# A change to a kernel

A Trainium2 kernel in raw Bass. Each change is traced through the code before it is run; then its result is given, and at the end why.

## The inputs

From the reference program:

~~~python
kernel_name = 'mk_perceiver_d2_seqx_r4_91a6d5'
~~~

The reference program's inputs, by name, type and shape:

~~~text
x: float32 [32, 64, 256]
ctx_1024: float32 [32, 1601, 256]
L0_xattn_W: float32 [256, 512]
L0_xattn_b: float32 [256]
L0_attn_Wq: float32 [256, 256]
L0_attn_bq: float32 [256]
L0_attn_Wk: float32 [256, 256]
L0_attn_bk: float32 [256]
L0_attn_Wv: float32 [256, 256]
L0_attn_bv: float32 [256]
L0_attn_Wo: float32 [256, 256]
L0_attn_bo: float32 [256]
L0_attn_slopes: float32 [16]
L0_ffn_w_gate: float32 [8, 256]
L0_ffn_w1: float32 [8, 256, 128]
L0_ffn_w2: float32 [8, 128, 256]
L0_ffn_w3: float32 [8, 256, 128]
L0_ffn_sw1: float32 [256, 256]
L0_ffn_sw2: float32 [256, 256]
L0_ffn_sw3: float32 [256, 256]
L0_ffn_expert_bias: float32 [8]
L1_xattn_Wq: float32 [256, 256]
L1_xattn_bq: float32 [256]
L1_xattn_Wk: float32 [256, 256]
L1_xattn_bk: float32 [256]
L1_xattn_Wv: float32 [256, 256]
L1_xattn_bv: float32 [256]
L1_xattn_Wo: float32 [256, 256]
L1_xattn_bo: float32 [256]
L1_attn_dw_w: float32 [256, 1, 4]
L1_attn_dw_b: float32 [256]
L1_attn_pw_w: float32 [256, 256]
L1_attn_pw_b: float32 [256]
L1_attn_conv_gamma: float32 [256]
L1_attn_gru_gamma: float32 [256]
L1_attn_ff_gamma: float32 [256]
L1_attn_w_hg: float32 [4, 64, 192]
L1_attn_w_out: float32 [4, 96, 64]
L1_attn_w_gate: float32 [256, 682]
L1_attn_w_value: float32 [256, 682]
L1_attn_w_ff_out: float32 [682, 256]
L1_ffn_w1: float32 [1024, 256]
L1_ffn_w2: float32 [256, 1024]
~~~

## The kernel

This version passes the check below. Parts that the changes do not touch are left out, as marked.

~~~python
from contextlib import ExitStack
import concourse.bass as bass
from concourse import mybir
F32 = mybir.dt.float32
BF16 = mybir.dt.bfloat16
ACT = mybir.ActivationFunctionType
ALU = mybir.AluOpType
AX = mybir.AxisListType
P = 128
B, S, D = 32, 64, 256
KEYS = 1601
H, HD = 16, 16
C = D // P
NT = B * S // P
G = 4
NG = NT // G
GT = G * P
LN_EPS = 1e-5
KT = (KEYS + P - 1) // P
KF = KEYS // P
# ... lines 21 to 24 left out
E, EH = 8, 128
# ... lines 26 to 33 left out
class Chain:
    def __init__(self, eng, sem, base=0):
        self.eng, self.sem, self.base, self.n = eng, sem, base, 0
    def __call__(self, ins):
        self.n += 1
        ins.then_inc(self.sem, 1)
    def wait(self, met=None):
        if met:
            hold(self.eng, self.sem, self.base + self.n, met)
        else:
            self.eng.wait_ge(self.sem, self.base + self.n)
def hold(eng, sem, value, passed):
    eng.wait_ge(sem, value)
    eng.sem_inc(passed)
class Space:
    def __init__(self, nc, ctx, tag):
        self.nc, self.ctx, self.tag = nc, ctx, tag
    def sem(self, name):
        return self.ctx.enter_context(self.nc.semaphore(f"{self.tag}_{name}"))
    def sb(self, name, shape, dt=F32):
        return self.ctx.enter_context(self.nc.sbuf_tensor(f"{self.tag}_{name}", shape, dt))
    def ps(self, name, shape, dt=F32):
        return self.ctx.enter_context(self.nc.psum_tensor(f"{self.tag}_{name}", shape, dt))
def phase_context_sums(nc, d, keep):
    with ExitStack() as ctx:
        sp = Space(nc, ctx, "p0")
        NB = 4
        buf = [sp.sb(f"ctx{n}", [P, KT, D]) for n in range(NB)]
# ... lines 62 to 65 left out
        c2 = sp.sb("c2", [B, D])
        sum_ps = sp.ps("sum_ps", [P, C, B])
        c2_ps = sp.ps("c2_ps", [B, D])
        landed = [sp.sem(f"ctx_landed{n}") for n in range(NB)]
        summed = [sp.sem(f"summed{n}") for n in range(NB)]
# ... lines 71 to 78 stand in the diff
                sync.dma_start(keep.x[:, :, :], d["x"].rearrange("(t p) f -> p t f", p=P)).then_inc(keep_in, 16)
                sync.dma_start(keep.ident[:, :], d["ident"]).then_inc(keep_in, 16)
                sync.dma_start(keep.mask[:, :], d["mask"]).then_inc(keep_in, 16)
                sync.dma_start(w2[:, :, :], d["l0w"][:, L0_W.index("xa_w2"), :, :]).then_inc(weights_in, 16)
                sync.dma_start(bias[:, :], d["xa_b"].partition_broadcast(B)).then_inc(weights_in, 16)
# ... lines 84 to 86 left out
                with sync.Fori(0, B // NB) as i:
                    for n in range(NB):
                        sync.wait_ge(reduced[n], i + 1)
                        src = d["ctx"][bass.ds(i * (NB * KEYS) + n * KEYS, KF * P), :]
                        sync.dma_start(buf[n][:, 0:KF, :], src.rearrange("(p t) f -> p t f", p=P)).then_inc(landed[n], 16)
                        tail = d["ctx"][bass.ds(i * (NB * KEYS) + n * KEYS + KF * P, KR), :]
                        sync.dma_start(buf[n][0:KR, KF, :], tail).then_inc(landed[n], 16)
                for buf_, src in keep.l0_loads:
                    sync.dma_start(buf_, src, allow_slow_non_contiguous=True).then_inc(keep.l0_in, 16)
                sync.wait_ge(c2_ready, 1)
                sync.dma_start(d["c2_scratch"], c2[:, :]).then_inc(c2_stored, 16)
# ... lines 98 to 105 stand in the diff
                for n in range(NB):
                    z = pool.memset(buf[n][:, KF, :], 0.0)
                pool.memset(keep.ones[:, :], 1.0)
                z = pool.memset(keep.neg_half[:, :], -0.5)
                z.then_inc(zeroed, 1)
            @block.tensor
            def _(pe):
                pe.wait_ge(zeroed, 1)
                with pe.Fori(0, B // NB) as i:
# ... lines 115 to 124 left out
                mm.then_inc(c2_mm, 1)
            @block.vector
            def _(dve):
                for n in (NB - 2, NB - 1):
                    dve.sem_inc(summed[n], 1)
                with dve.Fori(0, B // NB) as i:
                    for n in range(NB):
                        hold(dve, landed[n], i * 32 + 32, passed)
                        hold(dve, summed[(n - 2) % NB], i + 1, passed)
# ... lines 134 to 138 left out
                dve.wait_ge(c2_mm, 1)
                dve.wait_ge(weights_in, 32)
                dve.scalar_tensor_tensor(out=c2[:, :], in0=c2_ps[:, :], scalar=1.0 / KEYS, in1=bias[:, :],
                                         op0=ALU.mult, op1=ALU.add).then_inc(c2_ready, 1)
class LayerNorm:
    def __init__(self, sp, keep, per, met):
        self.met = met
        self.per, self.keep = per, keep
# ... lines 147 to 149 left out
        self.stats_ready, self.rstd_ready, self.norm_ready, self.turned, self.nT_ready, self.pool_eps = (
            sp.sem(n) for n in ("ln_stats_ready", "ln_rstd_ready", "ln_norm_ready", "ln_turned", "ln_nT_ready", "ln_eps"))
    def at(self, i, k):
        return i * self.per + (k + 1)
    def dve(self, dve, chain, i, k, x, out):
        for j in range(G):
            chain(dve.bn_stats(self.stats[:, j, :], x(j)))
        chain.wait(self.met)
        for j in range(G):
            last = dve.bn_aggr(self.mv[:, j, :], self.stats[:, j, :])
        last.then_inc(self.stats_ready, 1)
        dve.wait_ge(self.rstd_ready, self.at(i, k))
        for j in range(G):
            last = dve.tensor_scalar(out(j), x(j), self.mv[:, j, 0:1], self.rstd[:, j:j + 1], ALU.subtract, ALU.mult)
        last.then_inc(self.norm_ready, 1)
    def pool(self, pool, i, k):
        hold(pool, self.stats_ready, self.at(i, k), self.met)
        pool.tensor_scalar(self.rstd[:, :], self.mv[:, :, 1], LN_EPS, None, ALU.add).then_inc(self.pool_eps, 1)
        pool.wait_ge(self.pool_eps, self.at(i, k))
        pool.tensor_tensor(self.rstd[:, :], self.rstd[:, :], self.keep.neg_half[:, 0:G], ALU.pow)\
            .then_inc(self.rstd_ready, 1)
def phase_layer0(nc, d, keep):
    with ExitStack() as ctx:
        sp = Space(nc, ctx, "p1")
        W, wg, bq, bk, bv, bo, dist, slopes = keep.l0
# ... lines 175 to 177 left out
        nb = sp.sb("n", [P, G, D])
        nT = sp.sb("nT", [P, C, GT])
        bdq = sp.sb("bdq", [P, C, GT // S, 2, S])
        kT = sp.sb("kT", [P, C, GT])
        V = sp.sb("V", [P, G, D])
# ... lines 183 to 191 left out
        A = sp.ps("A", [P, 4, 512])
        Q = sp.ps("Q", [P, 4, 512])
        Y = A[:, 2:4, :]
        (prep_done, x_biased, y_ready, y_used, q_ready, k_ready, q_evac, k_evac, s_ready, s_used,
         shifted, exp_ready, p_ready, pt_turned, pt_ready, o_ready, o0_ready, oT_ready, hh_ready, th_ready,
         hT_ready, lg_ready, lg_used, dve_self, prep_self, first_kept) = (sp.sem(n) for n in (
             "prep_done", "x_biased", "y_ready", "y_used", "q_ready", "k_ready", "q_evac", "k_evac",
             "s_ready", "s_used", "shifted", "exp_ready", "p_ready", "pt_turned", "pt_ready", "o_ready", "o0_ready",
             "oT_ready", "hh_ready", "th_ready", "hT_ready", "lg_ready", "lg_used", "dve_self", "prep_self", "first_kept"))
        n_in = len(keep.l0_loads)
        met = keep.passed
        ln = LayerNorm(sp, keep, 3, met)
        def xt(i, j):
# ... lines 205 to 216 stand in the diff
                    ln.pool(pool, i, 1)
                    hold(pool, ln.norm_ready, ln.at(i, 1), met)
                    pool.tensor_tensor(group(keep.x, i), group(keep.x, i),
                                       bo[:, :].unsqueeze(1).to_broadcast([P, G, D]), ALU.add).then_inc(x_biased, 1)
# ... lines 221 to 230 stand in the diff
                    turn(0)
                    turn(1)
# ... lines 233 to 241 stand in the diff
                    for h in range(2):
                        act.wait_ge(pt_turned, 2 * i + h + 1)
                        act.activation(PT[:, 0, :, :].rearrange("p (c j) q -> p c (j q)", c=2), A[:, 0:2, :], ACT.Copy)\
                            .then_inc(pt_ready, 1)
                        act.wait_ge(o_ready, 2 * i + h + 1)
                        act.wait_ge(oT_ready, 2 * i + h + 1)
                        act.activation(O0[:, :, :, :].rearrange("p a g q -> p (a g) q"), Q[:, 2 * h:2 * h + 2, :].rearrange("p a (g e q) -> p (a g) e q", e=2, q=S)[:, :, 0, :],
                                       ACT.Copy, scale=keep.mask[:, 0:1]).then_inc(o0_ready, 1)
# ... lines 250 to 267 stand in the diff
                        for j in range(G):
                            for c in range(C):
                                mm = pe.matmul(Y[:, j // 2, (j % 2) * D:(j % 2 + 1) * D], src(c, j), w[:, c, :],
                                               start=(c == 0), stop=(c == C - 1))
                        mm.then_inc(y_ready, 1)
                    def columns(out, w):
                        for m in range(C):
                            for c in range(C):
                                mm = pe.matmul(out[:, m, :], w[:, c, m * P:(m + 1) * P], nT[:, c, :],
                                               start=(c == 0), stop=(c == C - 1))
# ... lines 278 to 284 stand in the diff
                    columns(Q[:, 0:2, :], W["wq"]).then_inc(q_ready, 1)
                    columns(Q[:, 2:4, :], W["wk"]).then_inc(k_ready, 1)
                    rows(tok, W["wv"], 1)
                    pe.wait_ge(q_evac, i + 1)
                    pe.wait_ge(k_evac, i + 1)
                    for h in range(2):
                        pe.wait_ge(s_used, 2 * i + h + 1)
                        for c in range(C):
                            for b in range(4):
                                for j in range(4):
                                    r, t0 = slice(32 * j, 32 * j + 32), (4 * h + b) * S
                                    mm = pe.matmul(Q[:, j, (4 * c + b) * S:(4 * c + b + 1) * S],
                                                   bdq[r, c, 4 * h + b, :, :].rearrange("p e q -> p (e q)"), kT[r, c, t0:t0 + S],
# ... lines 298 to 301 left out
                    for h in range(2):
                        pe.wait_ge(p_ready, 2 * i + h + 1)
                        for t in range(2):
                            for c in range(C):
                                for j in range(4):
                                    mm = pe.transpose(A[:, 2 * t + c, j * P:(j + 1) * P],
                                                      SA[h][:, j, 4 * c + 2 * t:4 * c + 2 * t + 2, :], keep.ident[:, :])
                        mm.then_inc(pt_turned, 1)
                        hold(pe, pt_ready, 4 * i + 2 * h + 2, met)
                        for t in range(2):
                            for c in range(C):
                                for e in range(2):
                                    for j in range(4):
                                        r = slice(S * e, S * e + S)
                                        mm = pe.matmul(Q[32 * j:32 * j + 32, 2 * h + e, (2 * t + c) * P:(2 * t + c + 1) * P],
# ... lines 317 to 321 left out
                    turn(2)
                    columns(Q[:, 0:2, :], W["sw1"])
                    columns(Q[:, 2:4, :], W["sw3"]).then_inc(hh_ready, 1)
                    for j in range(G):
                        for c in range(C):
                            mm = pe.matmul(A[:, 0, j * E:(j + 1) * E], tok(c, j), wg[:, c, :],
                                           start=(c == 0), stop=(c == C - 1))
                    mm.then_inc(lg_ready, 1)
# ... lines 330 to 339 stand in the diff
                    for par in range(2):
                        prep(dve.tensor_tensor(bqm[:, c, par:par + 1], bq[:, c:c + 1], keep.mask[:, 2 + par:3 + par], ALU.mult))
                prep(dve.tensor_tensor(alibi[:, :, :], dist[:, :].unsqueeze(1).to_broadcast([P, 8, S]),
                                       slopes[:, :].unsqueeze(2).to_broadcast([P, 8, S]), ALU.mult))
# ... lines 344 to 369 stand in the diff
                    for h in range(2):
                        sa = SA[h][:, :, :, :].rearrange("p j g k -> p (j g) k")
                        dve.wait_ge(s_ready, 2 * i + h + 1)
                        for c in range(C):
                            ins = dve.tensor_tensor(
                                SA[h][:, :, 4 * c:4 * c + 4, :], Q[:, :, 4 * c * S:(4 * c + 4) * S].rearrange("p j (b k) -> p j b k", b=4),
                                alibi[:, 4 * c:4 * c + 4, :].unsqueeze(2).to_broadcast([P, 4, 4, S]), ALU.add)
                        ins.then_inc(s_used, 1)
# ... lines 378 to 391 left out
                    for h in range(2):
                        dve.wait_ge(pt_turned, 2 * i + h + 1)
                        dve.tensor_copy(PT[:, 1, :, :].rearrange("p (c j) q -> p c (j q)", c=2), A[:, 2:4, :])\
                            .then_inc(pt_ready, 1)
                        dve.wait_ge(o0_ready, 2 * i + h + 1)
                        for e in range(2):
                            ins = dve.scalar_tensor_tensor(
                                out=oT[:, h, :, e, :], in0=Q[:, 2 * h + e, :].rearrange("p (g a q) -> p g a q", a=2, q=S)[:, :, 1, :],
                                scalar=keep.mask[:, 1:2], in1=O0[:, e, :, :], op0=ALU.mult, op1=ALU.add)
                        ins.then_inc(oT_ready, 1)
# ... lines 402 to 407 stand in the diff
                    ch.wait()
                    dve.scalar_tensor_tensor(out=hT[:, :, :], in0=u[:, :, :], scalar=0.5, in1=Q[:, 2:4, :],
                                             op0=ALU.mult, op1=ALU.mult).then_inc(hT_ready, 1)
# ... lines 411 to 417 stand in the diff
        GE = E * E
        w13 = sp.sb("w13", [P, C, E, D])
        w2 = sp.sb("w2", [P, E, D])
        ebias = sp.sb("ebias", [P, E])
        pair = sp.sb("pair", [P, NT, 2])
# ... lines 423 to 454 left out
        (in_, shifted, exped, cnt_ready, tot_mm, first_mm, first_ready, tab_mm, tab_ready, table_in, onew_ready,
         one_ready, turned, oneT_ready, hh_ready, th_ready, hid_ready, sT_mm, sT_ready, out_mm, dve_self) = (
             sp.sem(n) for n in (
                 "in", "shifted", "exped", "cnt_ready", "tot_mm", "first_mm", "first_ready", "tab_mm", "tab_ready",
                 "table_in", "onew_ready", "one_ready", "turned", "oneT_ready", "hh_ready", "th_ready", "hid_ready",
                 "sT_mm", "sT_ready", "out_mm", "dve_self"))
        wsum_in, wsum_ready, wsum_mm = (sp.sem(n) for n in ("wsum_in", "wsum_ready", "wsum_mm"))
# ... lines 462 to 467 left out
        with nc.Block() as block:
# ... lines 469 to 495 left out
            def _(pe):
# ... lines 497 to 509 left out
                def turn(q):
                    if q >= 2:
                        pe.wait_ge(oneT_ready, q - 1)
                    for t in range(4):
                        mm = pe.transpose(X[q % 2][:, t, :], onew[:, 4 * q + t, :, :, :].rearrange("p s g e -> p (s g e)"),
                                          keep.ident[:, :])
                    mm.then_inc(turned, 1)
# ... lines 517 to 546 left out
            def _(dve):
# ... lines 548 to 598 left out
                for s in range(2):
                    last = dve.tensor_tensor(onew[:, :, s, :, :].rearrange("p t g e -> p t (g e)"),
# ... lines 601 to 603 left out
                def evac(q):
                    dve.wait_ge(turned, q + 1)
# ... lines 606 to 640 left out
def phase_queries(nc, d, keep):
    with ExitStack() as ctx:
        sp = Space(nc, ctx, "pq")
        wq, bq, bq4, bo = sp.sb("wq", [P, C, D]), sp.sb("bq", [P, C]), sp.sb("bq4", [P, C]), sp.sb("bo", [P, D])
        nb = sp.sb("n", [P, G, D])
        nT = sp.sb("nT", [P, C, GT])
        A, Q = sp.ps("A", [P, C, GT]), sp.ps("Q", [P, C, GT])
        passed = keep.passed
        in_, bias_ready, q_ready, q_evac, x_biased, dve_self = (sp.sem(n) for n in (
            "in", "bias_ready", "q_ready", "q_evac", "x_biased", "dve_self"))
        ln = LayerNorm(sp, keep, 1, passed)
        def xt(i, j):
            return keep.x.rearrange("p t f -> p (t f)")[:, bass.ds(i * (G * D) + j * D, D)]
        with nc.Block() as block:
# ... lines 655 to 668 left out
            def _(act):
                act.wait_ge(bias_ready, 1)
                with act.Fori(0, NG) as i:
                    act.wait_ge(ln.turned, ln.at(i, 0))
                    act.activation(nT[:, 0, :], A[:, 0, :], ACT.Copy).then_inc(ln.nT_ready, 1)
# ... lines 674 to 677 left out
                    last.then_inc(q_evac, 1)
            @block.tensor
            def _(pe):
                pe.wait_ge(in_, 48)
                with pe.Fori(0, NG) as i:
                    pe.wait_ge(ln.norm_ready, ln.at(i, 0))
# ... lines 684 to 686 left out
                    mm.then_inc(ln.turned, 1)
                    pe.wait_ge(ln.nT_ready, 2 * ln.at(i, 0))
                    pe.wait_ge(q_evac, i + 1)
# ... lines 690 to 694 left out
            def _(dve):
                dve.sem_inc(q_evac, 1)
                dve.wait_ge(in_, 48)
                dve.tensor_scalar(bq4[:, :], bq[:, :], HD ** -0.5, None, ALU.mult).then_inc(bias_ready, 1)
                PER = 4
                with dve.Fori(0, NG) as i:
                    ch = Chain(dve, dve_self, i * PER)
                    ln.dve(dve, ch, i, 0, lambda j: xt(i, j), lambda j: nb[:, j, :])
                    dve.wait_ge(ln.turned, ln.at(i, 0))
                    dve.tensor_copy(nT[:, 1, :], A[:, 1, :]).then_inc(ln.nT_ready, 1)
                    assert ch.n == PER
def phase_context_attention(nc, d, keep):
    with ExitStack() as ctx:
        sp = Space(nc, ctx, "p3")
# ... lines 709 to 713 left out
        NPR = 3
        W = {n: sp.sb(f"w_{n}", [P, C, D]) for n in ("wk", "wv", "wo")}
        bk, bv = sp.sb("bk", [P, C]), sp.sb("bv", [P, D])
# ... lines 717 to 724 left out
        V = [sp.sb(f"V{s}", [P, KT, D]) for s in range(2)]
# ... lines 726 to 740 left out
        O = sp.ps("O", [P, C, P])
        RY = sp.ps("RY", [P, 512])
        R, Y = RY[:, 0:C * S].rearrange("p (c q) -> p c q", c=C), RY[:, C * S:C * S + D]
        landed, turned, k1_ready, split, pool_self = (sp.sem(n) for n in (
            "rows_landed", "rows_turned", "k1_ready", "split", "pool_self"))
        stacked = [sp.sem(f"stacked{c}") for c in range(C)]
        passed = keep.passed
        (in_, cleared, m_filled, m_used, bd_ready, bd_free, s_filled, s_used, max_ready, exp_ready, t_filled, t_used,
         o_ready, o_used, spread_ready, r_ready, oT_ready, y_ready, y_used, dve_self) = (sp.sem(n) for n in (
# ... lines 750 to 753 left out
        NQ = len(KCH)
# ... lines 755 to 757 left out
        def turn(g):
            return [("turn", g, c) for c in range(C)]
# ... lines 760 to 772 left out
        def load(sync, batch):
            src = d["ctx"][bass.ds(batch * KEYS, KF * P), :]
            sync.dma_start(rows[:, 0:KF, :], src.rearrange("(p t) f -> p t f", p=P)).then_inc(landed, 16)
            sync.dma_start(rows[0:KR, KF, :], d["ctx"][bass.ds(batch * KEYS + KF * P, KR), :]).then_inc(landed, 16)
# ... lines 777 to 786 left out
        def fill(pe, f, s, batch):
# ... lines 788 to 790 left out
            if kind == "turn":
# ... lines 792 to 797 left out
                if f == LAST_TURN:
                    pe.wait_ge(m_filled, F + 1)
                    pe.sem_inc(turned, 1)
# ... lines 801 to 816 left out
        def drain(dve, f, s, batch):
# ... lines 818 to 820 left out
            if kind == "turn":
                n = (min(4 * a + 4, KT) - 4 * a) * P
                ins = dve.tensor_copy(rowsT[:, b, 4 * a * P:4 * a * P + n], bank[:, 0:n])
            elif kind == "key":
# ... lines 825 to 828 left out
                ins = dve.scalar_tensor_tensor(out=rest[a % 2][:, 0:kn], in0=bank[:, 0:kn], scalar=bk[:, b:b + 1],
                                               in1=parts[b][0][:, k0:k0 + kn], op0=ALU.add, op1=ALU.subtract)
            else:
                n = min(2 * a + 2, KT) - 2 * a
                ins = dve.tensor_tensor(V[s][:, 2 * a:2 * a + n, :], bank[:, 0:n * D].rearrange("p (t f) -> p t f", t=n),
                                        bv[:, :].unsqueeze(1).to_broadcast([P, n, D]), ALU.add)
            ins.then_inc(m_used, 1)
        def first_part(act, f, s, batch, earlier=True):
# ... lines 837 to 843 left out
            act.activation(parts[b][0][:, k0:k0 + kn], M[(s + f) % 2][:, 0:kn], ACT.Identity, bias=bk[:, b:b + 1]).then_inc(k1_ready, 1)
# ... lines 845 to 858 left out
        with nc.Block() as block:
            @block.sync
            def _(sync):
                for n in W:
                    sync.dma_start(W[n][:, :, :], d["l1w"][:, L1_W.index(n), :, :]).then_inc(in_, 16)
                sync.dma_start(bk[:, :], d["l1bk"]).then_inc(in_, 16)
# ... lines 865 to 869 left out
                sync.wait_ge(turned, 1)
# ... lines 871 to 873 left out
                def body(i, last):
                    for s in range(2):
                        if not last:
                            hold(sync, turned, 2 * i + s + 2, passed)
                            load(sync, 2 * i + s + 2)
                        if not (last and s == 1):
                            for c in range(C):
                                hold(sync, s_filled, NQ * (16 * i + 8 * s + UC * (c + 1)), passed)
                                stack_keys(sync, 2 * i + s + 1, c)
                pairs_of_batches(sync, body)
            @block.gpsimd
            def _(pool):
# ... lines 886 to 895 left out
                def queries(ch, i, s):
# ... lines 897 to 905 left out
                    for j in range(UC):
                        r = slice(32 * j, 32 * j + 32)
                        for k, slots in enumerate(((0, 0, 0, 1), (2, 1))):
                            for to, part in enumerate(slots):
                                ins = pool.tensor_tensor(qs[s][32 * to:32 * to + 32, k, :, j, :, :],
# ... lines 911 to 920 left out
                PER = 2 * (5 + C * NQ)
                def body(i, last):
                    ch = Chain(pool, pool_self, i * PER + start.n)
                    queries(ch, i, 1)
                    parts_of(ch, 2 * i + 1)
                    if not last:
                        queries(ch, i + 1, 0)
                        parts_of(ch, 2 * i + 2)
                        assert ch.n == PER, ch.n
                pairs_of_batches(pool, body)
            @block.tensor
            def _(pe):
# ... lines 933 to 971 left out
                def body(i, last):
# ... lines 973 to 1013 left out
            def _(act):
# ... lines 1015 to 1024 left out
                def turned_out(i, s, u, which=range(NQ)):
                    g = 16 * i + 8 * s + u
                    for n in which:
                        w = (min(4 * n + 4, KT) - 4 * n) * P
                        act.wait_ge(t_filled, NQ * g + n + 1)
                        act.activation(probT[u % UC][:, 4 * n * P:4 * n * P + w], T[n % 2][:, 0:w], ACT.Copy).then_inc(t_used, 1)
                def body(i, last):
                    for s in range(2):
                        def prepared(k, m):
                            for f in list(slot(k))[m]:
                                if not (last and s == 1):
                                    first_part(act, f, 1 - s, 2 * i + s + 1)
                        for u in range(U):
                            prepared(u, slice(0, 1))
                            if u:
                                turned_out(i, s, u - 1, range(NQ - 2))
                            prepared(u, slice(1, 2))
                            exps(i, s, u)
                            if u:
                                turned_out(i, s, u - 1, range(NQ - 2, NQ))
                            prepared(u, slice(2, None))
                        prepared(U, slice(0, 1))
                        turned_out(i, s, U - 1, range(NQ - 2))
                        prepared(U, slice(1, None))
                        turned_out(i, s, U - 1, range(NQ - 2, NQ))
                        prepared(U + 1, slice(None))
                pairs_of_batches(act, body)
            @block.vector
            def _(dve):
# ... lines 1054 to 1062 left out
                PER = 4
                def body(i, last):
                    ch = Chain(dve, dve_self, i * PER)
                    for s in range(2):
                        def prepared(k, m=slice(None)):
                            for f in list(slot(k))[m]:
                                if not (last and s == 1):
                                    drain(dve, f, 1 - s, 2 * i + s + 1)
                        for u in range(U):
                            g = 16 * i + 8 * s + u
                            for n, (k0, kn) in enumerate(KCH):
                                hold(dve, s_filled, NQ * g + n + 1, passed)
                                ins = dve.tensor_tensor_reduce(prob[u % NPR][:, k0:k0 + kn], Sc[n % 2][:, 0:kn], zeros[:, 0:kn], 1.0, -3.0e38,
                                                               ALU.add, ALU.max, mx[u % NPR][:, n:n + 1])
                                ins.then_inc(s_used, 1)
                            dve.wait_ge(s_used, NQ * (g + 1) + 2)
                            dve.tensor_reduce(nmx[u % NPR][:, :], mx[u % NPR][:, :], AX.X, ALU.max, negate=True).then_inc(max_ready, 1)
                            prepared(u)
                        prepared(U)
                        dve.wait_ge(exp_ready, 16 * i + 8 * (s + 1))
                        ch(dve.reciprocal(rsum[:, :], sums[s][:, :]))
                        ch.wait()
                        dve.tensor_tensor(spreadr[:, :, :], rsum[:, :].unsqueeze(2).to_broadcast([P, U, 2 * HD]),
                                          maskd[:, :].unsqueeze(1).to_broadcast([P, U, 2 * HD]), ALU.mult).then_inc(spread_ready, 1)
                        prepared(U + 1, slice(0, 1))
                        dve.wait_ge(o_ready, 2 * (2 * i + s) + 2)
                        ch(dve.tensor_scalar(o0[:, :, :], O[:, :, 0:S], keep.mask[:, 0:1], None, ALU.mult))
                        ch.wait()
                        ins = dve.scalar_tensor_tensor(out=o1[:, :, :], in0=O[:, :, S:P], scalar=keep.mask[:, 1:2], in1=o0[:, :, :],
                                                       op0=ALU.mult, op1=ALU.add)
                        ins.then_inc(o_used, 1)
                        dve.wait_ge(o_used, 2 * i + s + 2)
                        dve.wait_ge(r_ready, 2 * i + s + 1)
                        dve.tensor_tensor(oT[:, :, s * S:(s + 1) * S], R, o1[:, :, :], ALU.mult).then_inc(oT_ready, 1)
                        prepared(U + 1, slice(1, None))
                    hold(dve, y_ready, i + 1, passed)
                    xi = keep.x.rearrange("p t f -> p (t f)")
                    xi = xi[:, i * D:(i + 1) * D] if last else xi[:, bass.ds(i * D, D)]
                    dve.tensor_tensor(xi, Y, xi, ALU.add).then_inc(y_used, 1)
                    assert ch.n == PER, ch.n
                pairs_of_batches(dve, body)
def phase_layer1(nc, d, keep):
    with ExitStack() as ctx:
        sp = Space(nc, ctx, "p4")
        NB = GT // S
# ... lines 1108 to 1124 left out
        nT = sp.sb("nT", [P, C, GT])
# ... lines 1126 to 1139 left out
        A, Q = sp.ps("A", [P, 4, 512]), sp.ps("Q", [P, 4, 512])
        Y = A[:, 2:4, :]
        passed = keep.passed
        (small_in, in_, cleared, prep, sq_ready, floor_ready, rs_ready, rb_ready, turned, nT_ready, cv_ready, y_biased,
         x_joined, y_ready, y_used, hg_ready, tanh_ready, z_ready, h_ready, ff_filled, tf_ready, ff_ready, xq_ready, xq_turned,
         xqT_ready, up_ready, gelu_ready, hq_ready, hq_turned, hqT_ready, dve_self, pool_self) = (sp.sem(n) for n in (
# ... lines 1146 to 1149 left out
        ln = LayerNorm(sp, keep, 2, passed)
# ... lines 1151 to 1156 left out
        def xt(i, j):
            return keep.x.rearrange("p t f -> p (t f)")[:, bass.ds(i * (G * D) + j * D, D)]
        def xg(i):
            return keep.x[:, bass.ds(i * G, G), :]
        def groups(eng, body):
            with eng.Fori(0, NG - 1) as i:
                body(i, False)
            body(NG - 1, True)
# ... lines 1165 to 1167 left out
        with nc.Block() as block:
            @block.sync
            def _(sync):
                for t, src in ((dw, d["dw"]), (dwb, d["dwb"]), (gam, d["gam"])):
                    sync.dma_start(full(t), src).then_inc(small_in, 16)
                for t, src in loads:
                    sync.dma_start(full(t), src).then_inc(in_, 16)
            @block.gpsimd
            def _(pool):
                pool.memset(uT[:, :, :, 0:K - 1], 0.0)
                pool.tensor_copy(identb[:, :], keep.ident[:, :]).then_inc(cleared, 1)
# ... lines 1179 to 1183 left out
                def start(ch, i):
                    rms(ch, i, 0)
                    hold(pool, rb_ready, 3 * i + 1, passed)
                    pool.tensor_tensor(first[:, :, :], first[:, :, :], pwb[:, :].unsqueeze(1).to_broadcast([P, G, D]), ALU.add)\
                        .then_inc(y_biased, 1)
                ln.pool(pool, 0, 0)
                begin = Chain(pool, pool_self)
                pool.wait_ge(in_, n_in)
                start(begin, 0)
                def body(i, last):
                    ch = Chain(pool, pool_self, i * 3 + begin.n)
                    rms(ch, i, 1)
                    for r in range(2):
                        hold(pool, tanh_ready, 2 * i + r + 1, passed)
                        pool.tensor_scalar(z[r][:, :, :], tg[r][:, :, :], 0.5, 0.5, ALU.mult, ALU.add).then_inc(z_ready, 1)
                    rms(ch, i, 2)
                    hold(pool, rb_ready, 3 * i + 3, passed)
                    pool.tensor_tensor(y[:, :, :], y[:, :, :], xg(i), ALU.add).then_inc(x_joined, 1)
                    if not last:
                        ln.pool(pool, i, START)
                        start(ch, i + 1)
                        assert ch.n == 3
                    ln.pool(pool, i, own(last))
                groups(pool, body)
            @block.scalar
            def _(act):
                act.wait_ge(prep, 1)
                def start(i):
                    act.wait_ge(turned, 3 * i + 1)
                    act.activation(uT[:, 0, :, K - 1:], A[:, 0, :].rearrange("p (b l) -> p b l", l=S), ACT.Copy).then_inc(nT_ready, 1)
                start(0)
                def body(i, last):
                    act.wait_ge(turned, 3 * i + 2)
                    act.activation(nT[:, 0, :], A[:, 0, :], ACT.Copy, scale=gam[:, 1, 0:1]).then_inc(nT_ready, 1)
                    for r in range(2):
                        src = (Q, A)[r]
                        act.wait_ge(hg_ready, 2 * i + r + 1)
                        act.activation(tg[r][:, :, :], src[:, 2:4, :], ACT.Tanh, scale=0.5)
                        act.activation(thid[r][:, :, :], src[:, 0:2, :], ACT.Tanh, scale=0.5).then_inc(tanh_ready, 1)
                    act.wait_ge(turned, 3 * i + 3)
                    act.activation(nT[:, 0, :], A[:, 0, :], ACT.Copy, scale=gam[:, 2, 0:1]).then_inc(nT_ready, 1)
                    for f in range(FC):
                        act.wait_ge(ff_filled, FC * i + f + 1)
                        act.activation(tf[f % 2][:, :], Q[:, 2 * (f % 2), :], ACT.Tanh, scale=0.5).then_inc(tf_ready, 1)
                    if not last:
                        start(i + 1)
                    def turned_hidden(j):
                        act.wait_ge(hq_turned, G * i + j + 1)
                        act.activation(hqT[j % 2][:, :, :].rearrange("p c t -> p (c t)"), A[:, 1, :].bitcast(BF16), ACT.Copy).then_inc(hqT_ready, 1)
                    for j in range(G):
                        act.wait_ge(up_ready, G * i + j + 1)
                        act.activation(hb[j % 2][:, :], Q[:, 2 * (j % 2):2 * (j % 2) + 2, :], ACT.Gelu, scale=gs[:, j:j + 1])\
                           .then_inc(gelu_ready, 1)
                        if j:
                            turned_hidden(j - 1)
                    turned_hidden(G - 1)
                groups(act, body)
            @block.tensor
            def _(pe):
                def turn(i, k):
                    pe.wait_ge(rb_ready, 3 * i + k + 1)
                    for c in range(C):
                        for j in range(G):
                            mm = pe.transpose(A[:, c, j * P:(j + 1) * P], rb[:, j, c * P:(c + 1) * P], keep.ident[:, :])
                    mm.then_inc(turned, 1)
                turn(0, 0)
                pe.wait_ge(in_, n_in)
                def body(i, last):
# ... lines 1252 to 1259 left out
                    pe.wait_ge(nT_ready, 6 * i + 4)
# ... lines 1261 to 1274 left out
                    pe.wait_ge(nT_ready, 6 * i + 6)
# ... lines 1276 to 1292 left out
                    if not last:
                        pe.wait_ge(nT_ready, 6 * i + 8)
# ... lines 1295 to 1326 left out
            def _(dve):
# ... lines 1328 to 1345 left out
                def convolve(ch, i):
                    dve.wait_ge(turned, 3 * i + 1)
                    dve.tensor_copy(uT[:, 1, :, K - 1:], A[:, 1, :].rearrange("p (b l) -> p b l", l=S)).then_inc(nT_ready, 1)
                    dve.wait_ge(nT_ready, 6 * i + 2)
# ... lines 1350 to 1352 left out
                    for k in range(1, K):
                        ch.wait()
                        for c in range(C):
                            ins = dve.scalar_tensor_tensor(out=cvv[:, c, :, :], in0=uT[:, c, :, k:k + S], scalar=dw[:, c, k:k + 1],
# ... lines 1357 to 1359 left out
                    ins.then_inc(cv_ready, 1)
                ln.dve(dve, pc, 0, 0, lambda j: xt(0, j), lambda j: first[:, j, :])
                dve.wait_ge(ln.norm_ready, 1)
# ... lines 1363 to 1365 left out
                PER = 66
                def body(i, last):
# ... lines 1368 to 1378 left out
                    dve.wait_ge(turned, 3 * i + 2)
                    dve.tensor_scalar(nT[:, 1, :], A[:, 1, :], gam[:, 1, 1:2], None, ALU.mult).then_inc(nT_ready, 1)
                    for r in range(2):
                        src = (Q, A)[r]
# ... lines 1383 to 1396 left out
                    dve.wait_ge(turned, 3 * i + 3)
                    dve.tensor_scalar(nT[:, 1, :], A[:, 1, :], gam[:, 2, 1:2], None, ALU.mult).then_inc(nT_ready, 1)
                    for f in range(FC):
# ... lines 1400 to 1404 left out
                        if f == 1 and not last:
                            ln.dve(dve, ch, i, START, lambda j: xt(i + 1, j), lambda j: first[:, j, :])
                        if f == 3 and not last:
                            hold(dve, ln.norm_ready, ln.at(i, START), passed)
# ... lines 1409 to 1414 left out
                    hold(dve, dve_self, i * PER + BASE + ch.n, passed)
                    dve.sem_inc(y_used, 1)
                    ln.dve(dve, ch, i, own(last), lambda j: xt(i, j), lambda j: y[:, j, :])
                    dve.wait_ge(ln.norm_ready, ln.at(i, own(last)))
# ... lines 1419 to 1428 left out
                    dve.tensor_copy(xqT[:, :, :].rearrange("p c t -> p (c t)"), A[:, 0, :].bitcast(BF16)).then_inc(xqT_ready, 1)
                    def down(j):
                        hold(dve, y_ready, YU * i + 4 + j, passed)
                        dve.scalar_tensor_tensor(out=xt(i, j), in0=Y[:, j % 2, 0:D], scalar=es[:, j:j + 1], in1=xt(i, j),
# ... lines 1433 to 1446 left out
                    hold(dve, y_used, YU * i + 1 + YU, passed)
                    assert last or ch.n == PER, ch.n
                groups(dve, body)
class Keep:
    def __init__(self, nc, ctx):
        def sb(name, shape):
            return ctx.enter_context(nc.sbuf_tensor(f"keep_{name}", shape, F32))
        self.x = sb("x", [P, NT, D])
        self.ident = sb("ident", [P, P])
# ... lines 1456 to 1458 left out
        self.w1q = ctx.enter_context(nc.sbuf_tensor("keep_w1q", [P, C, F1], BF16))
        self.w2q = ctx.enter_context(nc.sbuf_tensor("keep_w2q", [P, F1C, D], BF16))
        self.wfac = sb("wfac", [P, 2])
        self.passed = ctx.enter_context(nc.semaphore("passed"))
def layer0_inputs(nc, d, keep, ctx):
    def sb(name, shape):
        return ctx.enter_context(nc.sbuf_tensor(f"l0_{name}", shape, F32))
    W = {n: sb(f"w_{n}", [P, C, D]) for n in L0_W if n != "xa_w2"}
    wg, bq, bk = sb("wg", [P, C, E]), sb("bq", [P, C]), sb("bk", [P, C])
    bv, bo = sb("bv", [P, D]), sb("bo", [P, D])
    dist, slopes = sb("dist", [P, S]), sb("slopes", [P, 8])
# ... lines 1470 to 1475 stand in the diff
        (dist[:, :], d["dist"]),
        (slopes[0:S, :], head_pairs[0].partition_broadcast(S)), (slopes[S:P, :], head_pairs[1].partition_broadcast(S))]
def program(nc, d, out):
    with ExitStack() as ctx:
        keep = Keep(nc, ctx)
        with ExitStack() as routed:
            keep.first = routed.enter_context(nc.sbuf_tensor("keep_first", [E, NG, D], F32))
            keep.logits = routed.enter_context(nc.sbuf_tensor("keep_logits", [P, NT, E], F32))
            with ExitStack() as early:
                keep.c2bc = early.enter_context(nc.sbuf_tensor("keep_c2bc", [P, NT, D], F32))
# ... lines 1486 to 1489 left out
        with ExitStack() as late:
            keep.qT = late.enter_context(nc.sbuf_tensor("keep_qT", [P, C, B * S], F32))
# ... lines 1492 to 1495 left out
def phase_store(nc, keep, out):
    with nc.semaphore("out_stored") as stored, nc.Block() as block:
# ... lines 1498 to 1501 left out
def kernel(**inputs):
# ... lines 1503 to 1519 left out
    ins = {
        "x": a["x"].reshape(B * S, D),
        "ctx": a["ctx_1024"].reshape(B * KEYS, D),
        "ident": np.eye(P, dtype=f),
# ... lines 1524 to 1533 left out
    ins.update({
# ... lines 1535 to 1573 left out
~~~

## The check

Each version is built for the chip and then run in the instruction-level simulator with its race detector on. The run must end, and the outputs must be finite and agree with the reference within bounds. A version can fail by a data race, a semaphore race, a deadlock, NaN or inf, wrong values, a read of memory that it has not written, or a refusal by the build. The simulator fills memory that was never written with NaN and refuses most reads of bytes that still belong to an earlier tile.

## Change 1, to the kernel above

~~~diff
--- before.py
+++ after.py
@@ -71,8 +71,8 @@
         reduced = [sp.sem(f"reduced{n}") for n in range(NB)]
         weights_in, zeroed, sumT_ready = (sp.sem(n) for n in ("weights_in", "zeroed", "sumT_ready"))
         passed = keep.passed
-        c2_mm, c2_ready, c2_stored, keep_in, bc_in = (sp.sem(n) for n in (
-            "c2_mm", "c2_ready", "c2_stored", "keep_in", "bc_in"))
+        c2_mm, c2_ready, c2_stored, keep_in = (sp.sem(n) for n in (
+            "c2_mm", "c2_ready", "c2_stored", "keep_in"))
         with nc.Block() as block:
             @block.sync
             def _(sync):
@@ -98,8 +98,7 @@
                 sync.wait_ge(c2_stored, 16)
                 for h in range(2):
                     src = d["c2_scratch"].rearrange("(t h) f -> h t f", h=2)[h].partition_broadcast(S)
-                    sync.dma_start(keep.c2bc[h * S:(h + 1) * S, :, :], src).then_inc(bc_in, 16)
-                sync.wait_ge(bc_in, 32)
+                    sync.dma_start(keep.c2bc[h * S:(h + 1) * S, :, :], src).then_inc(keep.c2_in, 16)
                 sync.wait_ge(keep_in, 48)
             @block.gpsimd
             def _(pool):
@@ -205,12 +204,17 @@
             return keep.x.rearrange("p t f -> p (t f)")[:, bass.ds(i * (G * D) + j * D, D)]
         def group(t, i):
             return t[:, bass.ds(i * G, G), :]
+        def groups(eng, body):
+            with eng.Fori(0, NG - 1) as i:
+                body(i, False)
+            body(NG - 1, True)
         with nc.Block() as block:
             @block.gpsimd
             def _(pool):
+                ln.pool(pool, 0, 0)
                 pool.wait_ge(weights_in, 16 * n_in)
-                with pool.Fori(0, NG) as i:
-                    ln.pool(pool, i, 0)
+                pool.wait_ge(keep.c2_in, 32)
+                def body(i, last):
                     hold(pool, ln.norm_ready, ln.at(i, 0), met)
                     pool.tensor_tensor(group(keep.x, i), group(keep.x, i), group(keep.c2bc, i), ALU.add)\
                         .then_inc(x_biased, 1)
@@ -221,10 +225,13 @@
                     ln.pool(pool, i, 2)
                     hold(pool, ln.norm_ready, ln.at(i, 2), met)
                     pool.tensor_copy(keep.first[:, bass.ds(i, 1), :], nb[0:E, 0:1, :]).then_inc(first_kept, 1)
+                    if not last:
+                        ln.pool(pool, i, 3)
+                groups(pool, body)
             @block.scalar
             def _(act):
                 act.wait_ge(prep_done, 1)
-                with act.Fori(0, NG) as i:
+                def body(i, last):
                     def turn(k):
                         act.wait_ge(ln.turned, ln.at(i, k))
                         act.activation(nT[:, 0, :], A[:, 0, :], ACT.Copy).then_inc(ln.nT_ready, 1)
@@ -233,9 +240,9 @@
                     act.wait_ge(q_ready, i + 1)
                     for c in range(C):
                         for par in range(2):
-                            last = act.activation(bdq[:, c, :, par, :], Q[:, c, :].rearrange("p (b q) -> p b q", q=S), ACT.Identity,
+                            ins = act.activation(bdq[:, c, :, par, :], Q[:, c, :].rearrange("p (b q) -> p b q", q=S), ACT.Identity,
                                                   bias=bqm[:, c, par:par + 1], scale=keep.mask[:, 2 + par:3 + par])
-                    last.then_inc(q_evac, 1)
+                    ins.then_inc(q_evac, 1)
                     for h in range(2):
                         act.wait_ge(shifted, 2 * i + h + 1)
                         act.activation(SA[h][:, :, :, :], SA[h][:, :, :, :], ACT.Exp).then_inc(exp_ready, 1)
@@ -250,18 +257,20 @@
                     turn(2)
                     act.wait_ge(hh_ready, i + 1)
                     act.activation(th[:, :, :], Q[:, 0:2, :], ACT.Tanh, scale=0.5).then_inc(th_ready, 1)
+                groups(act, body)
             @block.tensor
             def _(pe):
+                def turn_rows(i, k):
+                    pe.wait_ge(ln.norm_ready, ln.at(i, k))
+                    for c in range(C):
+                        for j in range(G):
+                            mm = pe.transpose(A[:, c, j * P:(j + 1) * P], nb[:, j, c * P:(c + 1) * P], keep.ident[:, :])
+                    mm.then_inc(ln.turned, 1)
+                turn_rows(0, 0)
                 pe.wait_ge(weights_in, 16 * n_in)
-                with pe.Fori(0, NG) as i:
+                def body(i, last):
                     def turn(k):
-                        pe.wait_ge(ln.norm_ready, ln.at(i, k))
-                        for c in range(C):
-                            for j in range(G):
-                                mm = pe.transpose(A[:, c, j * P:(j + 1) * P],
-                                                  nb[:, j, c * P:(c + 1) * P],
-                                                  keep.ident[:, :])
-                        mm.then_inc(ln.turned, 1)
+                        turn_rows(i, k)
                         pe.wait_ge(ln.nT_ready, 2 * ln.at(i, k))
                     def rows(src, w, k):
                         pe.wait_ge(y_used, 4 * i + k + 1)
@@ -278,7 +287,7 @@
                         return mm
                     def tok(c, j):
                         return nT[:, c, j * P:(j + 1) * P]
-                    turn(0)
+                    pe.wait_ge(ln.nT_ready, 2 * ln.at(i, 0))
                     rows(tok, W["xa_w1"], 0)
                     turn(1)
                     pe.wait_ge(hT_ready, i + 1)
@@ -330,10 +339,18 @@
                     pe.wait_ge(hT_ready, i + 2)
                     rows(lambda c, j: hT[:, c, j * P:(j + 1) * P], W["sw2"], 3)
                     pe.wait_ge(lg_used, i + 1)
+                    if not last:
+                        turn_rows(i, 3)
+                groups(pe, body)
             @block.vector
             def _(dve):
                 for free in (y_used, hT_ready, s_used, oT_ready, first_kept):
                     dve.sem_inc(free, 1)
+                def start(ch, i, k, x):
+                    hold(dve, first_kept, i + 1 + k // 3, met)
+                    ln.dve(dve, ch, i, k, x, lambda j: nb[:, j, :])
+                begin = Chain(dve, dve_self)
+                start(begin, 0, 0, lambda j: xt(0, j))
                 dve.wait_ge(weights_in, 16 * n_in)
                 prep = Chain(dve, prep_self)
                 for c in range(C):
@@ -344,26 +361,27 @@
                 prep.wait()
                 dve.engine_nop().then_inc(prep_done, 1)
                 PER = 19
-                with dve.Fori(0, NG) as i:
-                    ch = Chain(dve, dve_self, i * PER)
+                def body(i, last):
+                    ch = Chain(dve, dve_self, i * PER + begin.n)
+                    def turned_out(k):
+                        dve.wait_ge(ln.turned, ln.at(i, k))
+                        dve.tensor_copy(nT[:, 1, :], A[:, 1, :]).then_inc(ln.nT_ready, 1)
                     def norm(k):
                         ln.dve(dve, ch, i, k, lambda j: xt(i, j), lambda j: nb[:, j, :])
-                        dve.wait_ge(ln.turned, ln.at(i, k))
-                        dve.tensor_copy(nT[:, 1, :], A[:, 1, :]).then_inc(ln.nT_ready, 1)
+                        turned_out(k)
                     def add_rows(k):
                         dve.wait_ge(y_ready, 4 * i + k + 1)
                         ins = dve.tensor_tensor(group(keep.x, i), Y.rearrange("p a (b f) -> p (a b) f", b=2), group(keep.x, i), ALU.add)
                         ins.then_inc(y_used, 1)
                         hold(dve, y_used, 4 * i + k + 2, met)
-                    hold(dve, first_kept, i + 1, met)
-                    norm(0)
+                    turned_out(0)
                     dve.wait_ge(x_biased, 2 * i + 1)
                     add_rows(0)
                     norm(1)
                     dve.wait_ge(k_ready, i + 1)
                     for c in range(C):
-                        last = dve.tensor_scalar(kT[:, c, :], Q[:, 2 + c, :], bk[:, c:c + 1], None, ALU.add)
-                    last.then_inc(k_evac, 1)
+                        ins = dve.tensor_scalar(kT[:, c, :], Q[:, 2 + c, :], bk[:, c:c + 1], None, ALU.add)
+                    ins.then_inc(k_evac, 1)
                     dve.wait_ge(y_ready, 4 * i + 2)
                     dve.tensor_tensor(V[:, :, :], Y.rearrange("p a (b f) -> p (a b) f", b=2),
                                       bv[:, :].unsqueeze(1).to_broadcast([P, G, D]), ALU.add).then_inc(y_used, 1)
@@ -402,6 +420,8 @@
                     dve.wait_ge(x_biased, 2 * i + 2)
                     add_rows(2)
                     norm(2)
+                    if not last:
+                        start(ch, i, 3, lambda j: xt(i + 1, j))
                     dve.wait_ge(th_ready, i + 1)
                     ch(dve.scalar_tensor_tensor(out=u[:, :, :], in0=th[:, :, :], scalar=1.0, in1=Q[:, 0:2, :],
                                                 op0=ALU.add, op1=ALU.mult))
@@ -411,7 +431,8 @@
                     dve.wait_ge(lg_ready, i + 1)
                     dve.tensor_copy(group(keep.logits, i), A[:, 0, 0:G * E].rearrange("p (j e) -> p j e", j=G)).then_inc(lg_used, 1)
                     add_rows(3)
-                    assert ch.n == PER, ch.n
+                    assert last or ch.n == PER, ch.n
+                groups(dve, body)
 def phase_experts(nc, d, keep):
     with ExitStack() as ctx:
         sp = Space(nc, ctx, "p2")
@@ -1470,6 +1491,7 @@
     head_pairs = d["slopes"].rearrange("(j a) -> a j", a=2)
     keep.l0 = W, wg, bq, bk, bv, bo, dist, slopes
     keep.l0_in = ctx.enter_context(nc.semaphore("l0_in"))
+    keep.c2_in = ctx.enter_context(nc.semaphore("c2_in"))
     keep.l0_loads = [(W[n][:, :, :], d["l0w"][:, L0_W.index(n), :, :]) for n in W] + [
         (wg[:, :, :], d["l0wg"]), (bq[:, :], d["l0bq"]), (bk[:, :], d["l0bk"]),
         (bv[:, :], d["l0bv"].partition_broadcast(P)), (bo[:, :], d["l0bo"].partition_broadcast(P)),
~~~

### Trace

1. The diff in order:
   - Phase 0 drops `bc_in`. The two `keep.c2bc` loads now increment `keep.c2_in`, and the sync wait for 32 goes.
   - `groups` runs `Fori(0, NG - 1)` and then a static body with `last=True`.
   - Pool: `ln.pool(pool, 0, 0)` is hoisted, a wait on `c2_in` is added, and `ln.pool(pool, i, 3)` closes each body but the last.
   - Scalar: body form, with `last` renamed `ins`.
   - Tensor: `turn_rows` writes A banks 0 and 1 from `nb`. It is called once before the loop and once at each non-last tail.
   - Vector: `start` normalises group 0 early and group i+1 after `norm(2)`. The chain base gains `begin.n`, and `turned_out` is split out.
   - `layer0_inputs` allocates `c2_in`.

2. Does c2bc arrive before use? The loads are two DMAs of +16 each, so `pool.wait_ge(keep.c2_in, 32)` needs both full counts. The Trainium skill's DMA page says only the full 16 per DMA means landed. The sole printed reader is the Pool add of `group(keep.c2bc, i)`, which follows that wait. The source is DRAM and its writer was awaited by `c2_stored` 16. The destination lives in the `early` stack, beyond phase 0, and SBUF `c2` is already stored. `keep.c2_in` is created next to `keep.l0_in`, and phase 0 already uses `keep.l0_loads`, so the name exists in time. Ordering holds.

3. Constants: NT=16, G=4, NG=4. The dynamic trips are i=0,1,2 and the static one is i=3. `at(i,3)=3i+4=at(i+1,0)`, so values run 1; 2,3,4; 5,6,7; 8,9,10; 11,12. Pool, Vector and Tensor each produce or consume 12 events, with no extra in the last body.

4. Chain counts. `begin.n` is 4 after four `bn_stats`. The old body counted 19 with three norms (12) plus 7 others. The new non-last body has norm(1), norm(2) and start (12) plus 7, again 19. Bases are 4, 23, 42 and 61, each equal to what was completed before. The last body counts 15 and its assert is relaxed by `last or`. The u-step wait after `start` includes start's four, because the same `ch` is passed.

5. Start-up cycle? Vector adds 1 to `first_kept`, holds for 1+0//3=1, runs bn_stats/bn_aggr on x group 0, and waits for `rstd_ready` 1. Pool runs `ln.pool(pool, 0, 0)` ahead of its weight waits, so it supplies 1. Tensor waits `norm_ready` 1, then transposes with `keep.ident`. x, ident and mask landed under `keep_in` 48, still waited in phase 0; `neg_half` was also written in phase 0. `weights_in` gates no operand of this early part.

6. Can `start(ch, i, 3, ...)` overwrite `nb` too soon? Readers of the norm(2) contents are the transposes and Pool's copy to `keep.first`. norm(2) ends in `turned_out(2)`, which waits `turned` at(i,2), carried by the last transpose. Then `hold(dve, first_kept, i + 1 + k // 3, met)` asks for i+2. With the initial 1, Pool's copy in body i makes exactly i+2. At i=0 that is 2, at i=2 it is 4. Both readers are covered.

7. Does that hold form a cycle? Pool in body i finishes `ln.pool(i,2)`, holds `norm_ready` at(i,2), copies, increments `first_kept`, and only then enters `ln.pool(i,3)`. Vector passes the hold, raises `stats_ready` to 3i+4, and waits `rstd_ready` 3i+4, which Pool supplies. Scalar and Tensor are not needed for this span beyond `turned` at(i,2), already given. No cycle.

8. stats, mv and rstd reuse: `turned` at(i,2) follows `norm_ready` at(i,2), which sits on the last Vector instruction reading mv and rstd. New bn_stats, bn_aggr and Pool writes come after that. `rstd_ready` also separates Pool's writes from Vector's reads.

9. x overlap. start reads group i+1, while `add_rows(3)` later writes group i. Pool, released by `norm_ready` at(i+1,0), may add c2bc into group i+1 during the Vector tail of i. Its bytes are disjoint from group i, and the normalisation reads have completed by that increment. `x_biased` then becomes 2i+3 early. Vector's wait for 2i+2 lies before start, so it has passed; its next wait is for 2i+3. Pool goes no further, since `ln.pool(i+1,1)` needs Vector's next statistics.

10. PSUM for `turn_rows(i, 3)`. It writes A banks 0 and 1. Bank 0 held the logits, and `pe.wait_ge(lg_used, i + 1)` immediately before it waits for Vector's copy. Bank 1's last readout, by Vector, and bank 0's by Scalar are behind `nT_ready` 2*at(i,2), inside turn(2). Concurrent `add_rows(3)` reads Y, which is banks 2 and 3; the Trainium skill's PSUM page says different banks run clean. Scalar next reads A only after `turned` at(i+1,0).

11. nT reuse: the copies for group i+1 wait for `turned` 3i+4. It comes from a transpose issued after the sw1, sw3 and gate matmuls, and the Trainium skill's TensorE page says matmuls complete in program order. `pe.wait_ge(ln.nT_ready, 2 * ln.at(i, 0))` then needs 2, 8, 14 and 20, matching two increments per event. Y reuse needs `y_used` 4i+5, the value after `add_rows(3)`.

12. Could a semaphore wait be overrun? `turned` advances past at(i,2) only after both nT copies; `norm_ready` advances past it only after Pool's `first_kept` and the transpose. Past at(i,3), the next `norm_ready` needs `turned` and `x_biased` from both waiters. `stats_ready` is paced by `rstd_ready`. None can overtake a pending wait.

13. Python scope: a body assignment to `last` would defeat `if not last`. The printed Scalar and kT uses are renamed; LayerNorm's `last` is local to its method. Lines 378 to 391 are left out and could touch the name or alias a buffer, but no printed line shows that. Static `i=3` goes through the same `bass.ds` and integer arithmetic legally. Operands keep their old engines and memories.

14. The riskiest access is the early write of `nb` for group i+1. It closes by `first_kept` i+2 together with `turned` at(i,2). The overlapped transpose closes by `lg_used`. No fault was found, so the forecast is that the version passes, with residual risk in unprinted lines.

Verdict before the run: it passes the check (chance of passing: 88 in 100).

### Result

The version passed the check.

## Why change 1 passed

A near version deadlocked:

~~~text
DeadlockException: Deadlock detected!
simulate(): machine quiescent with 23 timeline(s) still parked — deadlock:
  core 0 I-1085: parked on SemWait { wait: SyncWait { sync_type: semaphore, id: 151, ant_name: Some("p1_ln_turned"), wait_mode: sem_ge_reg, wait_value: None, wait_reg: Some("DVE_tmp_1082") }, receive_overhead_ns: 7 }
  core 0 I-1373: parked on SemWait { wait: SyncWait { sync_type: semaphore, id: 97, ant_name: Some("barrier_Pool_Activation_PE_DVE_SP_release"), wait_mode: sem_ge_imm, wait_value: Some(1), wait_reg: None }, receive_overhead_ns: 0 }
[cut]
~~~

From that version to this one:

~~~diff
--- before.py
+++ after.py
@@ -241,7 +241,7 @@
                     for c in range(C):
                         for par in range(2):
-                            last = act.activation(bdq[:, c, :, par, :], Q[:, c, :].rearrange("p (b q) -> p b q", q=S), ACT.Identity,
+                            ins = act.activation(bdq[:, c, :, par, :], Q[:, c, :].rearrange("p (b q) -> p b q", q=S), ACT.Identity,
                                                   bias=bqm[:, c, par:par + 1], scale=keep.mask[:, 2 + par:3 + par])
-                    last.then_inc(q_evac, 1)
+                    ins.then_inc(q_evac, 1)
                     for h in range(2):
                         act.wait_ge(shifted, 2 * i + h + 1)
@@ -381,6 +381,6 @@
                     dve.wait_ge(k_ready, i + 1)
                     for c in range(C):
-                        last = dve.tensor_scalar(kT[:, c, :], Q[:, 2 + c, :], bk[:, c:c + 1], None, ALU.add)
-                    last.then_inc(k_evac, 1)
+                        ins = dve.tensor_scalar(kT[:, c, :], Q[:, 2 + c, :], bk[:, c:c + 1], None, ALU.add)
+                    ins.then_inc(k_evac, 1)
                     dve.wait_ge(y_ready, 4 * i + 2)
                     dve.tensor_tensor(V[:, :, :], Y.rearrange("p a (b f) -> p (a b) f", b=2),
~~~

The easiest break is a Python name. Each engine's loop is now `def body(i, last)`, and the Vector body decides with `if not last:` whether to call `start(ch, i, 3, lambda j: xt(i + 1, j))`. The kT loop runs earlier in that body. This version stores its instruction in `ins`, so `last` is still False at the test for the dynamic trips.

The near version wrote `last = dve.tensor_scalar(kT[:, c, :], ...)`. An instruction object that tests as true makes `if not last` false, so no group i+1 normalisation is emitted. The check `assert last or ch.n == PER` is silenced by the same value, although the count would be 15, not 19.

Pool still emits `ln.pool(pool, i, 3)` and Tensor still emits `turn_rows(i, 3)`. At i=0 both need an event 4 that Vector no longer produces: `stats_ready` stays at 3, so `norm_ready` and `turned` stay at 3. Vector's next `turned_out(0)` waits for `ln.at(1, 0)` = 4. The message shows a register-valued wait on `p1_ln_turned` with `DVE_tmp_1082`, likely this one.

The deciding rule comes from the code: every `at(i, 3)` event needs all three engines. With the name intact, `first_kept` i+2, `turned` at(i,2) and `lg_used` i+1 guard the early reuse of `nb` and bank 0.

The trace in hindsight. The forecast was right. Step 13 decided it by naming that a body assignment to `last` would defeat `if not last`. Steps 3, 6, 7 and 10 close the event count, the `nb` reuse, the cycle and the bank reuse. Recounted, the chain bases 4, 23, 42, 61, the last count 15, and the `nT_ready` values 2, 8, 14, 20 all hold. Step 13 left lines 378 to 391 open. The pass settles that doubt for this build, since a truthy rebinding before `if not last` would have skipped `start` and stalled as the near version did. It also settles in the simulator that the left-out lines bring no race the checker sees; behaviour on a chip is not run.

To carry over. When a loop body becomes a function whose flag parameter gates a later cross-engine step, check that no assignment in the body rebinds the flag before its test, and that an assert using the same flag cannot hide the missing step.
